# A change to a kernel

A Trainium2 kernel in raw Bass. Each change is traced through the code before it is run; then its result is given, and at the end why.

## The inputs

From the reference program:

~~~python
kernel_name = 'mk_cond_seq_d2_seqx_r4_0ed798'
~~~

The reference program's inputs, by name, type and shape:

~~~text
x: float32 [8, 512, 256]
itok_B_0_15: int32 [8]
itok_B_34_63: int32 [8]
fside_Bx16xSxS_0: float32 [8, 16, 512, 512]
mask_Bx1xSxS_bk0: bool [8, 1, 512, 512]
L0_cond_down_W: float32 [64, 256]
L0_cond_down_b: float32 [64]
L0_cond_up_W: float32 [256, 64]
L0_cond_up_b: float32 [256]
L0_cond_expert_W: float32 [16, 64, 64]
L0_cond_expert_b: float32 [16, 64]
L0_cond_domain_emb: float32 [16, 64]
L0_cond_ln_gamma: float32 [256]
L0_cond_ln_beta: float32 [256]
L1_cond_W_ada: float32 [256, 512]
L1_cond_b_ada: float32 [512]
L1_cond_Wq: float32 [256, 256]
L1_cond_bq: float32 [256]
L1_cond_Wk: float32 [256, 256]
L1_cond_bk: float32 [256]
L1_cond_Wv: float32 [256, 256]
L1_cond_bv: float32 [256]
L1_cond_Wo: float32 [256, 256]
L1_cond_bo: float32 [256]
L1_cond_W1: float32 [256, 1024]
L1_cond_b1: float32 [1024]
L1_cond_W2: float32 [1024, 256]
L1_cond_b2: float32 [256]
L1_cond_g2: float32 [256]
L1_cond_beta2: float32 [256]
~~~

## The kernel

This version passes the check below. Parts that the changes do not touch are left out, as marked.

~~~python
from contextlib import ExitStack
import numpy as np
import concourse.bass as bass
from concourse import mybir
F32 = mybir.dt.float32
BF16 = mybir.dt.bfloat16
I32 = mybir.dt.int32
U8 = mybir.dt.uint8
ALU = mybir.AluOpType
ACT = mybir.ActivationFunctionType
P = 128
B, S, D = 8, 512, 256
H, HD = 16, 16
A, E = 64, 16
F = 1024
EPS = 1e-5
CH = 256
NCH = B * S // CH
CT = D // P
FT = F // P
GH = 4
NG = H // GH
TI = 2 * H
# ... lines 24 to 29 stand in the diff
BIG = 3.0e38
K_SLOTS = 5
DVE_MOVES = (9, 11, 12, 14, 16, 18, 21, 24, 25, 26, 28)
LAST_DVE_MOVES = DVE_MOVES + (30,)
RUNS = [(0, 3, 1), (48, 3, 2), (96, 2, 0)]
PE_AT = dict(up=0.3, v=(1.0, 2.0), q=(8.6, 10.0), xt1=12.6, k=(15.6, 16.3), down=(24.3, 25.3),
             pv=(13.6, 21.6, 29.6, 5.6), spread=(22.3, 6.3))
ACT_AT = dict(q=(11.0, 12.3), widen=(18.3, 2.3), spread=(23.6, 7.0), k=(17.0, 18.0), xT1=14.0, gelu=26.6)
DVE_AT = dict(x1=1.6, st0=2.3, mv0=2.6, v=3.0, n1=4.0, n2=6.3, st1=7.0, mv1=7.6, m1=8.3, m2=10.6, q=(11.6, 13.0),
              k=(17.6, 18.6), recip=(17.6, 1.6), ctx=(24.6, 8.6))
SP_AT = dict(tail=1.0, x=3.0, q=13.6, stack=(17.0, 19.0, 26.0), mask=12.0, mod=12.3, xt=27.0, k=19.6,
             keys=(20.3, 22.0, 27.0))
POOL_AT = dict(rs0=6, rs1=8, xs=10, mask=16, rs2=16)
# ... lines 43 to 49 stand in the diff
TWO_PI = 2 * np.pi
C1 = 6.28125
C2 = float(np.round((TWO_PI - C1) * 2**21) / 2**21)
C3 = float(TWO_PI - C1 - C2)
MAGIC = 1.5 * 2.0**23
PI_IN = 3.1415925
def stages(i):
    return dict(attn=0 <= i < NCH, prev=1 <= i <= NCH, nxt=0 <= i + 1 < NCH, pre=0 <= i + 2 < NCH,
                qv=0 <= i + 1 < NCH, down=i % 2 == 1 and 0 <= i + 3 < NCH)
def mid_at(m):
    at = MID
    if m == NCH - 2:
        at = dict(wo=(10.0, 10.3), x2=11.6, st2=12.3, mv2=13.3, copy=14.0, hn=16.0, ht=17.3)
    if m == NCH - 1:
        at = dict(wo=(9.6, 10.0), x2=10.3, st2=10.6, mv2=11.0, copy=11.3, hn=12.0, ht=12.3)
    return absolute(at, m + 1)
def ffn_at(f):
    at, i = dict(FFN, hT=FFN["hT"] - TI), f + 2
    if f == NCH - 3:
        at = dict(at, w1=(0.3, 1.0, 2.0, 3.0, 5.0, 5.3, 10.6, 11.0), tanh=(2.3, 4.3, 7.0, 12.3),
                  gate=(3.3, 5.3, 8.0, 13.3), w2=(5.6, 8.0, 12.0, 15.3, 16.0, 16.6, 17.0, 18.0), out=19.3, store=20.0)
    if f == NCH - 2:
        i = f + 1
        at = dict(hT=18.3, w1=(19.0, 20.0, 20.3, 21.0, 24.0, 24.6, 25.0, 26.0), tanh=(21.3, 22.3, 25.6, 27.3),
                  gate=(22.3, 23.3, 26.3, 28.0), w2=(26.6, 27.0, 28.0, 29.0, 29.3, 29.6, 30.3, 31.3), out=32.3,
                  store=33.0)
    if f == NCH - 1:
        i = f + 1
        at = dict(hT=13.0, w1=(14.0, 14.3, 14.6, 15.0, 15.3, 15.6, 16.0, 16.3), tanh=(14.6, 15.3, 16.0, 16.6),
                  gate=(15.0, 15.6, 16.3, 17.0), w2=(17.3, 17.6, 18.0, 18.3, 18.6, 19.0, 19.3, 19.6), out=20.0,
                  store=21.0)
# ... lines 81 to 84 left out
def wait(eng, sem, value):
    if value <= 0:
        return
    eng.wait_ge(sem, value)
# ... lines 89 to 105 left out
def build(nc, x, x_t, t_tok, e_tok, bias, mask, downT, upT, up_b, experts, gamma, beta,
# ... lines 107 to 116 left out
    q_rows = q_d.rearrange("c m n (d e) t -> c m (n d) e t", e=8)
    k_rows = k_d.rearrange("c m n (d e) t -> c m (n d) e t", e=8)
    emb_d = dram("emb_rows", (B, 2 * D), F32)
    with ExitStack() as ctx:
# ... lines 121 to 126 left out
        ident = sb("ident", [P, P])
        down_w = sb("down_w", [P, CT, A])
        fold = sb("fold", [A + 1, B, D])
        wq_s = sb("wq_s", [P, CT, D])
        wk_s = sb("wk_s", [P, CT, D])
        wv_s = sb("wv_s", [P, CT, D])
        wo_s = sb("wo_s", [P, CT, D])
        w1_s = sb("w1_s", [P, CT, F])
        w2_s = sb("w2_s", [P, FT, D])
        gamma_r = sb("gamma_r", [P, D])
        beta_r = sb("beta_r", [P, D])
        bo_r = sb("bo_r", [P, D])
        bv_r = sb("bv_r", [P, D])
        b2_r = sb("b2_r", [P, D])
        vec = sb("vec", [P, 18])
# ... lines 142 to 146 left out
        stq = sb("stq", [P, H, CH], BF16)
        stk = sb("stk", [P, 2, H, CH], BF16)
# ... lines 149 to 158 left out
        qb = sb("qb", [P, 3, 2 * CH], BF16)
        kb = [sb(f"kb{n}", [P, 3, 2 * CH], BF16) for n in range(2)]
# ... lines 161 to 165 left out
        sums = sb("sums", [P, 2, H])
# ... lines 167 to 188 left out
        ew_t = pt0[0:A + 1, 2144:2144 + B * (A + 1)].rearrange("p (b o) -> p b o", b=B)
        ada_r = pt0[:, 2688:3200]
        emb_s = pt0[0:B, 3200:3712]
        sm = pt0[:, 3712:3968].rearrange("p (k n) -> p k n", n=2 * B)
# ... lines 193 to 195 left out
        b1_diag = spare[:, 0:F].rearrange("p (f n) -> p f n", n=P)
# ... lines 197 to 199 left out
        sc = [ps("sc0"), ps("sc1")]
        tp = [ps("tp0"), ps("tp1")]
        pv = ps("pv")
        la, lb, lc = ps("la"), ps("lb"), ps("lc")
        def norm_bank(a):
            return sc[0] if a == 1 else la
        def q_bank(c):
            return tp[0] if c == 0 else lb
        def v_bank(c):
            return tp[1] if c == 0 else lb
# ... lines 210 to 217 stand in the diff
            return hn if a == 1 else xm
        def w1_bank(f, p):
            banks = {NCH - 1: (lc, sc[0], sc[1], tp[0]), NCH - 2: (lc, lb, lc, lb), NCH - 3: (lc, lb, lc, lc)}
            return banks.get(f, (lc, lc, lc, lc))[p]
        def w1_fix_bank(half):
            return (lc, la)[half]
        def inverse_bank(ri):
            return sc[0] if ri == 2 * NCH - 1 else pv
        def tanh_of(f, p):
            return mask_f[:, p % 2, :] if f == NCH - 1 else th[:, :]
        names = """
            vec_in down_in ada_in up_in norm_in k_w_in q_w_in v_w_in b2_in wo_in ffn_w_in expert0_in experts_in
            idx_ready setup_act setup_chain eff0 eff emb_sum emb_ready emb_out turned0 turned spread0
            spread fold_sum folded scaled w1_parts p_w1_sums a_w1_scaled d_w1 mask_in mask_ready masked
            sc_ready smax probs pt_ready copied_v copied_a pv_done x_in x1_in xt_in p_down
# ... lines 233 to 239 stand in the diff
        stk_in = [sem(f"stk_in{g}") for g in range(NG)]
        k_out = [[sem(f"k_out{e}{m}") for m in range(2)] for e in range(2)]
        q0_out = sem("q0_out")
        block = ctx.enter_context(nc.Block())
        @block.sync
        def _(sp):
            def load(sem_name, pairs):
                for dst, src in pairs:
                    sp.dma_start(dst, src).then_inc(s[sem_name], 16)
            def load_bias(n):
                wait(sp, s["pt_ready"], 2 * (n - NB) + 2)
                i, hh = n // H, n % H
                sp.dma_start(bias_s[:, n % NB, :, :], bias_v[(i // 2) * H + head_of(hh), i % 2]
                             ).then_inc(bias_in[n % NB], 16)
            def load_mask(i):
                wait(sp, s["mask_ready"], i)
                sp.dma_start(mask_raw[:, :, :], mask_v[i // 2, i % 2]).then_inc(s["mask_in"], 16)
            def store_queries(c):
                sp.wait_ge(s["d_q"], c + 1)
# ... lines 259 to 261 left out
            def store_keys(c):
                sp.wait_ge(s["d_k"], c + 1)
# ... lines 264 to 269 left out
            def store_early_keys(c, m):
                if m == 0:
                    sp.wait_ge(s["half_lo"], c + 1)
                else:
                    sp.wait_ge(s["d_k"], c + 1)
                cols = slice(m * CH, (m + 1) * CH)
                sp.dma_start(k_d[c, m, 0:3].rearrange("n p t -> p n t"), kb[c][:, :, cols]).then_inc(k_out[c % 2][m], 16)
                sp.dma_start(k_d[c, m, 3:5].rearrange("n p t -> p n t"), kb[c][:, 0:2, cols]).then_inc(k_out[c % 2][m], 16)
            def load_queries(i, g):
                wait(sp, s["sc_ready"], TI * (i - 1) + TG * (g + 1))
                sp.wait_ge(s["q_out"], 32 * (i + 1))
                if i == 0:
                    sp.wait_ge(q0_out, 16)
                for row, parts, _ in RUNS:
                    n = parts * HD
                    sp.dma_start(stq[row:row + n, GH * g:GH * g + GH, :],
                                 q_rows[i, g % 2, 0:n, GH * (g // 2):GH * (g // 2) + GH, :]).then_inc(stq_in[g], 16)
            def load_half_keys(b, g, e):
                wait(sp, s["sc_ready"], TI * (2 * b - 1) + TG * (g + 1))
                sp.wait_ge(k_out[e][g % 2], 32 * (b + 1))
                for row, parts, k0 in RUNS:
                    n = parts * HD
                    sp.dma_start(stk[row:row + n, e, GH * g:GH * g + GH, :],
                                 k_rows[2 * b + e, g % 2, k0 * HD:k0 * HD + n, GH * (g // 2):GH * (g // 2) + GH, :]
                                 ).then_inc(stk_in[g], 16)
# ... lines 295 to 297 left out
            def load_x(a):
                wait(sp, s["d_x1"], 1 if a == 2 else a if a > 2 else 0)
                if a == 1:
                    sp.dma_start(outb[:, :].rearrange("p (j n) -> p j n", j=2), x_v[a]).then_inc(s["x1_in"], 16)
                else:
                    sp.dma_start(xin[:, :, :], x_v[a]).then_inc(s["x_in"], 16)
            def load_xt(b):
                wait(sp, s["p_down"], b)
                sp.dma_start(xT[:, :, :], xt_v[b]).then_inc(s["xt_in"], 16)
            def load_mod(b):
                sp.wait_ge(s["emb_out"], 16)
                sp.wait_ge(s["d_xm"], 2 * b)
                sp.dma_start(mod[:, :], emb_d[b:b + 1].to_broadcast([P, 2 * D])).then_inc(s["mod_in"], 16)
# ... lines 311 to 318 left out
            sp.wait_ge(s["idx_ready"], 1)
            load_expert(0, "expert0_in")
            load_x(0)
            load_x(1)
            load("ada_in", [(w_ada_s, w_ada.rearrange("(c p) n -> p c n", p=P)),
                            (ada_r, b_ada.to_broadcast([P, 2 * D]))])
            for b in range(1, B):
                load_expert(b, "experts_in")
            load_xt(1)
# ... lines 328 to 355 stand in the diff
                def steps(t, at):
# ... lines 357 to 362 stand in the diff
                            load_keys(i // 2, NG - 1)
                    if pre and a + 1 < NCH and t == AT["x"]:
                        load_x(a + 1)
                    if qv and t == AT["q"]:
                        store_queries(c)
                    if nxt and t in AT["stack"]:
                        load_queries(i + 1, AT["stack"].index(t))
# ... lines 370 to 379 left out
                    for f in range(max(0, i - 2), min(i, NCH)):
                        if at == ffn_at(f)["store"]:
                            sp.wait_ge(s["d_out"], f + 1)
                            sp.dma_start(out_v[f], outb[:, :].rearrange("p (j n) -> p j n", j=2)
                                         ).then_inc(s["out_out"], 16)
# ... lines 385 to 387 left out
            sp.wait_ge(s["out_out"], 16 * NCH)
        @block.gpsimd
        def _(pool):
            count = [0]
            def link(ins):
                count[0] += 1
# ... lines 394 to 399 stand in the diff
                n = H * i + hh
                pool.wait_ge(bias_in[n % NB], 16 * (n // NB + 1))
                pool.wait_ge(s["mask_ready"], i + 1)
                tile = bias_s[:, n % NB, :, :]
                pool.tensor_tensor(tile, mask_f[:, :, :], tile, ALU.subtract).then_inc(s["masked"], 1)
            def convert_mask(i):
                pool.wait_ge(s["mask_in"], 16 * (i + 1))
                wait(pool, s["masked"], H * i)
# ... lines 408 to 421 left out
            def residual(a):
                pool.wait_ge(s["d_xm"], a + 1)
                wait(pool, s["d_x2"], a - XR + 1)
                if a == 0:
                    pool.wait_ge(s["v_w_in"], 48)
                pool.tensor_tensor(xs[:, a % XR, :, :], rows_out(a)[:, :, :],
                                   bo_r[:, :].unsqueeze(1).to_broadcast([P, 2, D]), ALU.add).then_inc(s["g_xs"], 1)
            ok, bad = sm[:, 2, 0:B], sm[:, 3, 0:B]
            def effective(b0, b1):
# ... lines 431 to 436 left out
                link(pool.tensor_tensor(ew_fin[:, b0:b1, :], ident[0:A, 0:A].unsqueeze(1).to_broadcast([A, n, A]),
                                        badb, ALU.mult))
                pool.tensor_tensor(ew_t[0:A, b0:b1, A], ew_all[:, b0:b1, A], ew_all[:, b0:b1, A + 1], ALU.add
                                   ).then_inc(s["eff"], 1)
                pool.tensor_tensor(ew_fin[:, b0:b1, :], ew_fin[:, b0:b1, :], ew_all[:, b0:b1, 0:A], ALU.add
                                   ).then_inc(s["eff"], 1)
            inverse0(0)
            inverse0(1)
            effective(1, B)
# ... lines 446 to 455 stand in the diff
                for hh in range(H + 1):
                    if pre and hh == AT["rs0"]:
                        inverse0(a)
                    if pre and hh == AT["rs1"]:
                        inverse1(a)
                    if pre and hh == AT["xs"]:
                        residual(a)
                    if nxt and hh == AT["mask"]:
                        convert_mask(i + 1)
                    if i > 0 and hh == (9 if i == NCH - 1 else AT["rs2"]):
                        pool.wait_ge(s["d_mv2"], m + 1)
                        wait(pool, s["d_hn"], m)
                        rsqrt(mv2[:, :, 1], rs2[:, :]).then_inc(s["g_rs2"], 1)
                        pool.wait_ge(s["a_x2"], m + 1)
                        pool.wait_ge(s["b2_in"], 16)
# ... lines 471 to 477 stand in the diff
        def _(pe):
            def transposes(dst, src, done):
                for ct in range(CT):
                    for j in range(2):
                        last = pe.transpose(dst[:, ct * CH + j * P:ct * CH + (j + 1) * P],
                                            src[:, j, ct * P:(ct + 1) * P], ident[:, :])
                last.then_inc(s[done], 1)
            def adapter_down(b, ct):
                if ct == 0:
                    pe.wait_ge(s["xt_in"], 16 * (b + 1))
                    wait(pe, s["a_gelu"], b)
                last = pe.matmul(lc[0:A, :], down_w[:, ct, :], xT[:, ct, :], start=(ct == 0), stop=(ct == CT - 1))
                if ct == CT - 1:
                    last.then_inc(s["p_down"], 1)
            def adapter_up(a):
                pe.wait_ge(s["a_gelu"], a // 2 + 1)
# ... lines 494 to 520 left out
            def first_embedding():
                pe.wait_ge(s["ada_in"], 32)
                pe.wait_ge(s["emb0_ready"], 1)
                for j in range(2):
                    last = pe.matmul(lb[:, :], emb0[:, j, :], w_ada_s[:, j, :], start=(j == 0), stop=(j == 1))
                last.then_inc(s["emb0_sum"], 1)
            def embedding():
                pe.wait_ge(s["ada_in"], 32)
                pe.wait_ge(s["emb0_ready"], 1)
# ... lines 530 to 533 left out
            def turn_experts(b0, b1, done):
                for b in range(b0, b1):
                    last = pe.transpose(pv[0:A, b * A:(b + 1) * A], ew_fin[:, b, :], ident[0:A, 0:A])
                last.then_inc(s[done], 1)
            def early_parts(m):
                for what, w, c in (("k0", wk_s, 0), ("k1", wk_s, 1), ("q0", wq_s, 0)):
                    if m == 0 and what == "k0":
                        pe.wait_ge(s["k_w_in"], 16)
                        pe.wait_ge(s["a_xt1"], 1)
                        pe.wait_ge(s["folded"], 2)
                    if m == 0 and what == "k1":
                        pe.wait_ge(s["a_xt1"], 2)
                    if m == 0 and what == "q0":
                        pe.wait_ge(s["scaled"], 1)
                        pe.wait_ge(s["emb_ready"], 1)
                    for ct in range(CT):
                        last = pe.matmul(early_bank(what, m)[:, 0:CH], w[:, ct, m * P:(m + 1) * P],
                                         xT1[c][:, ct, :], start=(ct == 0), stop=(ct == CT - 1))
                    if m == 0:
# ... lines 553 to 558 stand in the diff
            pe.wait_ge(s["down_in"], 16)
            adapter_down(0, 0)
            adapter_down(0, 1)
            pe.wait_ge(s["eff0"], 1)
            turn_experts(0, 1, "turned0")
            pe.wait_ge(s["up_in"], 32)
            pe.wait_ge(s["spread0"], 1)
            fold_expert(0, tp[1], 0).then_inc(s["fold_sum"], 1)
            pe.wait_ge(s["folded"], 1)
            adapter_up(0)
# ... lines 569 to 574 stand in the diff
            fold_expert(1, tp[1], 1)
            for b in range(2, 4):
                fold_expert(b, sc[1], b % 2)
# ... lines 578 to 583 stand in the diff
            turn_rows(0)
# ... lines 585 to 598 stand in the diff
                def norm_steps(t):
                    if pre and t == AT["up"]:
                        wait(pe, s["a_xt1"], a)
                        wait(pe, s["d_out"], i - 2)
# ... lines 603 to 625 left out
                def shift_sums(half):
                    cols = slice(half * 512, (half + 1) * 512)
                    if half == 0:
                        pe.wait_ge(s["w1_parts"], 1)
                        pe.wait_ge(s["ffn_w_in"], 32)
                        pe.wait_ge(s["a_gelu"], 2)
# ... lines 632 to 639 left out
                def ffn_steps(f, at):
                    when = ffn_at(f)
                    if at in when["w1"]:
                        ft = when["w1"].index(at)
                        p = ft // 2
                        if ft == 0:
                            pe.wait_ge(s["a_hT"], f + 1)
                            pe.wait_ge(s["a_gelu"], min(B, 2 + i // 2))
                        if ft % 2 == 0 and w1_bank(f, p) is lc:
                            wait(pe, s["d_act"], 4 * f + (p - 1 if p > 1 and w1_bank(f, p - 1) is lb else p))
# ... lines 650 to 659 left out
                    if at in when["w2"]:
                        k = when["w2"].index(at)
                        j = k // 4
                        if k == 0:
                            pe.wait_ge(s["a_xt1"], min(i + 3, NCH))
                            wait(pe, s["d_out"], f)
# ... lines 666 to 668 left out
                        rows = la[:, j * D:(j + 1) * D]
# ... lines 670 to 672 left out
                        if k == 7:
                            last.then_inc(s["p_w2"], 1)
# ... lines 675 to 716 left out
                def steps(t, at):
# ... lines 718 to 724 left out
                    for g in range(NG):
                        if (prev if g == NG - 1 else attn) and t == AT["pv"][g]:
                            weigh(g)
                    for r in range(2):
                        if (prev if r else attn) and t == (4.0 if i == NCH else AT["spread"][r]):
                            spread_inverses(r)
# ... lines 731 to 738 stand in the diff
                def turn(n):
                    pe.wait_ge(s["probs"], n + 1)
                    wait(pe, s["copied_a" if on_act(n - 2) else "copied_v"], moved(n - 1, on_act(n - 2)))
                    for kt in range(KT):
                        last = pe.transpose(tp[n % 2][:, kt * P:(kt + 1) * P],
                                            bias_s[:, n // 2 % NB, n % 2, kt * P:(kt + 1) * P], ident[:, :])
                    last.then_inc(s["pt_ready"], 1)
                if i == 1:
                    pe.wait_ge(s["wo_in"], 16)
# ... lines 748 to 756 left out
        def _(act):
            def adapter_gelu(b):
                act.wait_ge(s["p_down"], b + 1)
                wait(act, s["p_up"], 2 * b)
                act.activation(h2[0:A, :], lc[0:A, :], ACT.Gelu, bias=vec[0:A, VEC["down_b"]:VEC["down_b"] + 1]
                               ).then_inc(s["a_gelu"], 1)
# ... lines 763 to 768 left out
            def queries(c, part):
# ... lines 770 to 776 left out
                else:
                    act.wait_ge(s["d_qr"], c + 1)
                    act.copy(qb[:, 1, :], q_bank(c)[:, :]).then_inc(s["a_q1"], 1)
            def keys(c, part):
# ... lines 781 to 789 left out
                else:
                    act.wait_ge(s["d_kr"], c + 1)
                    act.copy(kb[c % 2][:, 1, :], k_bank(c)[:, :]).then_inc(s["a_k1"], 1)
            def early_part(what, m, part):
                bank = early_bank(what, m)[:, 0:CH]
                dst = (qb if what == "q0" else kb[int(what[1])])[:, part, m * CH:(m + 1) * CH]
                u = ("k0", "k1", "q0").index(what) + 1
                if part == 0:
                    bias = nbq[:, m:m + 1] if what == "q0" else vec[:, VEC["bk"] + m:VEC["bk"] + m + 1]
                    if m == 0:
                        act.wait_ge(s["half_p"], u)
                        act.activation(dst, bank, ACT.Identity, bias=bias).then_inc(s["half_hi"], 1)
                    elif what == "q0":
                        act.wait_ge(s["p_q"], 1)
                        act.activation(dst, bank, ACT.Identity, bias=bias).then_inc(s["a_q0"], 1)
                    else:
                        act.wait_ge(s["p_k"], u)
                        act.activation(dst, bank, ACT.Identity, bias=bias).then_inc(s["a_k0"], 1)
                elif m == 0:
                    act.wait_ge(s["half_rest"], u)
                    act.copy(dst, bank).then_inc(s["half_mid"], 1)
                elif what == "q0":
                    act.wait_ge(s["d_qr"], 1)
                    act.copy(dst, bank).then_inc(s["a_q1"], 1)
                else:
                    act.wait_ge(s["d_kr"], u)
                    act.copy(dst, bank).then_inc(s["a_k1"], 1)
# ... lines 817 to 838 stand in the diff
            act.copy(fold[:, 4:6, :].rearrange("p b d -> p (b d)"), lb[0:A + 1, :])
            act.copy(fold[:, 6:8, :].rearrange("p b d -> p (b d)"), lc[0:A + 1, :]).then_inc(s["folded"], 1)
            copy_rows(0)
            copy_rows(1)
            early_part("k0", 0, 0)
            early_part("k1", 0, 0)
            early_part("k0", 0, 1)
            early_part("q0", 0, 0)
            early_part("k1", 0, 1)
            early_part("k0", 1, 0)
# ... lines 849 to 868 stand in the diff
                def norm_steps(t):
                    if qv and t in AT["q"]:
                        queries(c, AT["q"].index(t))
                    if pre and t in AT["k"]:
                        keys(a, AT["k"].index(t))
# ... lines 874 to 890 left out
                def mid_steps(m, at):
                    if at == mid_at(m)["copy"]:
                        act.wait_ge(s["d_mv2"], m + 1)
                        wait(act, s["d_out"], m - 1)
                        act.copy(x2s[m % 2][:, :], lb[:, :]).then_inc(s["a_x2"], 1)
                def steps(t, at):
                    norm_steps(t)
                    if i == 1 and t in W1_AT["scale"]:
                        ct = W1_AT["scale"].index(t)
                        act.wait_ge(s["p_w1_sums"], 2)
                        act.activation(w1_s[:, ct, :], w1_s[:, ct, :], ACT.Identity,
                                       scale=vec[:, VEC["g2"] + ct:VEC["g2"] + ct + 1]).then_inc(s["a_w1_scaled"], 1)
# ... lines 903 to 906 left out
                    for r in range(2):
                        if (prev if r else attn) and t == AT["widen"][r]:
# ... lines 909 to 911 left out
                            act.copy(rwide[:, :, :].rearrange("p j (h d) -> p j h d", d=HD),
                                     rinv[:, :, :].unsqueeze(3).to_broadcast([P, 2, 8, HD])).then_inc(s["a_wide"], 1)
                        if (prev if r else attn) and t == (4.3 if i == NCH else AT["spread"][r]):
# ... lines 915 to 917 left out
                            act.copy(rin[:, :], inverse_bank(ri)[:, CH:2 * CH]).then_inc(s["a_rin"], 1)
                def soften(t):
                    hh, j = t // 2, t % 2
# ... lines 921 to 924 left out
                    act.activation(tile, tile, ACT.Exp, bias=mx[:, t:t + 1], scale=-1.0,
                                   accum_out=sums[:, j, head_of(hh):head_of(hh) + 1]).then_inc(s["probs"], 1)
                def move(n):
                    act.wait_ge(s["pt_ready"], n + 1)
                    wait(act, s["pv_done"], n // TG - 1)
                    act.copy(pT[n // TG % 2][:, n // 2 % GH, :, (n % 2) * P:(n % 2 + 1) * P],
                             tp[n % 2][:, :].rearrange("p (k q) -> p k q", k=KT)).then_inc(s["copied_a"], 1)
# ... lines 932 to 937 left out
        def _(dve):
            counts = dict(setup_chain=0, pre_chain=0, mid_chain=0)
            def step(chain, ins):
                counts[chain] += 1
                ins.then_inc(s[chain], 1)
# ... lines 943 to 955 left out
            def angles():
                tf, q0, hi, lo, r, q1 = (sm[:, k, 0:B] for k in range(4, 10))
# ... lines 958 to 967 left out
            def turns_of_angles():
# ... lines 969 to 979 left out
                dve.tensor_scalar(sm[:, 11, :], arg, -PI_IN, PI_IN, ALU.max, ALU.min).then_inc(s["idx_ready"], 1)
            def gate_embedding():
# ... lines 982 to 988 left out
                last.then_inc(s["emb0_ready"], 1)
# ... lines 990 to 999 left out
            def modulation():
# ... lines 1001 to 1003 left out
                dve.tensor_tensor(emb_s[:, D:2 * D], tp[0][0:B, D:2 * D], ada_r[0:B, D:2 * D], ALU.add
                                  ).then_inc(s["emb_ready"], 1)
            def first_modulation():
                dve.wait_ge(s["emb0_sum"], 1)
# ... lines 1008 to 1010 left out
                dve.tensor_tensor(mod[:, D:2 * D], lb[:, D:2 * D], ada_r[:, D:2 * D], ALU.add).then_inc(s["mod_in"], 1)
            def shift_parts():
                su(dve.memset(ones, 1.0))
                su(dve.tensor_tensor(shift_c, vec[:, VEC["beta2"]:VEC["beta2"] + CT], vec[:, VEC["g2"]:VEC["g2"] + CT],
                                     ALU.subtract))
                for ct in range(CT):
                    su(dve.tensor_scalar(shift_w[:, ct, :], ones, shift_c[:, ct:ct + 1], None, ALU.mult))
            def row_stats(chain, rows, stats):
                after(chain)
                for j in range(2):
                    ins = dve.bn_stats(stats[:, j, :], rows[:, j * D:(j + 1) * D])
# ... lines 1022 to 1068 left out
            def shift(a):
# ... lines 1070 to 1075 left out
                scaled(norm_bank(a), lambda j: dst[:, j, :], lambda j: rs1[a % 2][:, j:j + 1],
                       ALU.mult, mod[:, D:2 * D], ALU.add).then_inc(s["d_xm"], 1)
            def query_parts(c, part):
# ... lines 1079 to 1086 left out
                else:
                    dve.wait_ge(s["a_q1"], c + 1)
                    dve.tensor_tensor(qb[:, 2, :], bank[:, :], qb[:, 1, :], ALU.subtract).then_inc(s["d_q"], 1)
# ... lines 1090 to 1102 left out
            def early_rest(what, m):
# ... lines 1104 to 1106 left out
                if m == 0:
                    dve.wait_ge(s["half_hi"], u)
# ... lines 1109 to 1114 left out
                last.then_inc(s["half_rest" if m == 0 else "d_qr" if what == "q0" else "d_kr"], 1)
            def early_low(what, m):
                bank, u = early_bank(what, m)[:, 0:CH], ("k0", "k1", "q0").index(what) + 1
                b, cols = qb if what == "q0" else kb[int(what[1])], slice(m * CH, (m + 1) * CH)
                if m == 0:
                    dve.wait_ge(s["half_mid"], u)
                elif what == "q0":
                    dve.wait_ge(s["a_q1"], 1)
                else:
# ... lines 1124 to 1135 stand in the diff
                                  bv_r[:, :].rearrange("p (h d) -> p h d", d=HD).unsqueeze(1).to_broadcast(
                                      [P, 2, H, HD]), ALU.add).then_inc(s["d_v"], 1)
            su(dve.memset(h2[A:A + 1, :], 1.0))
            su(dve.memset(ew_t[A:A + 1, :, 0:A], 0.0))
            su(dve.memset(ew_t[A:A + 1, :, A:A + 1], 1.0))
            dve.wait_ge(s["vec_in"], 64)
# ... lines 1142 to 1148 left out
            dve.tensor_copy(ew_t[0:A, 0, 0:A], pv[0:A, 0:A]).then_inc(s["spread0"], 1)
            dve.wait_ge(s["fold_sum"], 1)
            dve.tensor_copy(fold[:, 0, :], tp[1][0:A + 1, 0:D]).then_inc(s["folded"], 1)
# ... lines 1152 to 1172 left out
            early_rest("k0", 0)
            early_rest("k1", 0)
            early_low("k0", 0)
            early_rest("q0", 0)
            early_low("k1", 0)
            early_rest("k0", 1)
# ... lines 1179 to 1194 stand in the diff
                def norm_steps(t):
                    if pre and t == AT["x1"]:
                        add_residual(a)
                    if pre and t == AT["st0"]:
# ... lines 1199 to 1219 left out
                def mid_steps(m, at):
# ... lines 1221 to 1226 left out
                    if at == when["st2"]:
                        dve.wait_ge(s["d_x2"], m + 1)
                        row_stats("mid_chain", lb, st2)
                    if at == when["mv2"]:
                        mean_var("mid_chain", st2, mv2, "d_mv2")
                    if at == when["hn"]:
                        dve.wait_ge(s["g_rs2"], m + 1)
                        dve.wait_ge(s["a_x2"], m + 1)
                        wait(dve, s["p_ht"], m)
                        for j in range(2):
# ... lines 1237 to 1242 stand in the diff
                        cols = slice(half * 512, (half + 1) * 512)
                        dve.wait_ge(s["p_w1_sums"], half + 1)
                        dve.wait_ge(s["a_w1_scaled"], 2)
                        for ct in range(CT):
                            last = dve.scalar_tensor_tensor(out=w1_s[:, ct, cols], in0=w1_fix_bank(half)[:, :],
                                                            scalar=1.0 / D, in1=w1_s[:, ct, cols], op0=ALU.mult,
                                                            op1=ALU.add)
                        last.then_inc(s["d_w1"], 1)
                def ffn_steps(f, at):
                    when = ffn_at(f)
                    if at in when["gate"]:
                        p = when["gate"].index(at)
                        dve.wait_ge(s["a_th"], 4 * f + p + 1)
                        wait(dve, s["p_w2"], f)
                        dve.scalar_tensor_tensor(out=act_s[:, 2 * p:2 * p + 2, :].rearrange("p c n -> p (c n)"),
                                                 in0=tanh_of(f, p), scalar=1.0, in1=w1_bank(f, p)[:, :], op0=ALU.add,
                                                 op1=ALU.mult).then_inc(s["d_act"], 1)
                    if at == when["out"]:
                        dve.wait_ge(s["p_w2"], f + 1)
                        dve.wait_ge(s["g_x2"], f + 1)
                        wait(dve, s["out_out"], 16 * f)
                        dve.scalar_tensor_tensor(out=outb[:, :], in0=la[:, :], scalar=0.5, in1=x2s[f % 2][:, :],
                                                 op0=ALU.mult, op1=ALU.add).then_inc(s["d_out"], 1)
                def invert_sums(r):
# ... lines 1267 to 1269 left out
                    dve.reciprocal(rinv[:, :, :], sums[:, :, 8 * r:8 * r + 8]).then_inc(s["d_recip"], 1)
                def divide(r):
                    ri = 2 * (i - r) + r
                    dve.wait_ge(s["pv_done"], 2 * ri + 2)
                    dve.wait_ge(s["a_rin"], ri + 1)
                    wait(dve, s["p_wo"], i - r)
# ... lines 1276 to 1281 stand in the diff
                        if (prev if r else attn) and t == AT["recip"][r]:
                            invert_sums(r)
                        if (prev if r else attn) and t == AT["ctx"][r]:
                            divide(r)
# ... lines 1286 to 1289 left out
                def find_max(t):
                    n = H * i + t // 2
                    dve.wait_ge(s["sc_ready"], TI * i + t + 1)
# ... lines 1293 to 1298 left out
                def move(n):
                    dve.wait_ge(s["pt_ready"], n + 1)
                    wait(dve, s["pv_done"], n // TG - 1)
                    dve.tensor_copy(pT[n // TG % 2][:, n // 2 % GH, :, (n % 2) * P:(n % 2 + 1) * P],
                                    tp[n % 2][:, :].rearrange("p (k q) -> p k q", k=KT)).then_inc(s["copied_v"], 1)
# ... lines 1304 to 1362 left out
~~~

## The check

Each version is built for the chip and then run in the instruction-level simulator with its race detector on. The run must end, and the outputs must be finite and agree with the reference within bounds. A version can fail by a data race, a semaphore race, a deadlock, NaN or inf, wrong values, a read of memory that it has not written, or a refusal by the build. The simulator fills memory that was never written with NaN and refuses most reads of bytes that still belong to an earlier tile. The race detector takes semaphore waits and drains, with what follows from them, as order. Queue order serves between TensorE's matmuls and transposes, except in the row-tile case below; on another engine it does not order a compute instruction's write after an earlier compute instruction's read, whatever the distance. It also counts as data races, when nothing orders them, two engines on one PSUM bank and 32-partition quadrant, reads included; two matmuls from different row tiles of one tiling mode into one bank and quadrant; and two Pool instructions in which different Q7 cores both read or both write the same 16 partitions, the cores being counted from each operand's start partition. A wait on an engine's compute instruction covers its earlier compute instructions. Most reads of SBUF or PSUM bytes last written under another tensor's name are refused, padding included.

## Change 1, to the kernel above

~~~diff
--- before.py
+++ after.py
@@ -24,6 +24,7 @@
 TG = 2 * GH
 KT = S // P
 LAG = 3
+PARTS = dict(q=(0, 1, 2, 0, 1, 2, 0, 1), k=(1, 2, 0, 2, 0, 1, 0, 1))
 NB = 8
 XR = 4
 MASKED = 1e30
@@ -43,7 +44,7 @@
 MID = dict(wo=(21.0, 21.6), x2=22.6, st2=23.6, mv2=24.3, copy=25.0, hn=27.0, ht=28.6)
 FFN = dict(hT=30.0, w1=(3.0, 4.0, 8.0, 9.0, 13.0, 13.6, 17.6, 18.3), tanh=(5.0, 9.6, 14.3, 19.0),
            gate=(6.0, 10.3, 15.3, 19.6), w2=(19.0, 20.0, 23.6, 24.6, 25.6, 26.0, 27.0, 28.0), out=29.6, store=31.0)
-W1_AT = dict(sums=(18.0, 19.0), scale=(20.3, 21.3), lift=(22.0, 23.0))
+W1_AT = dict(parts=(19.0, 20.3, 21.0), sums=(18.0, 19.0), scale=(20.3, 21.3), lift=(22.0, 23.0))
 GATE = 1.702 / 2
 LAST = NCH
 VEC = {"bq": 0, "bk": 2, "g2": 4, "beta2": 6, "b1": 8, "down_b": 16, "freq": 17}
@@ -210,8 +211,24 @@
         def k_bank(c):
             return sc[1] if c == 1 else lb
         def early_bank(what, m):
-            return {("k0", 0): lb, ("k1", 0): sc[1], ("q0", 0): tp[0],
-                    ("k0", 1): la, ("k1", 1): sc[0], ("q0", 1): pv}[what, m]
+            return {("k0", 0): tp[0], ("k1", 0): pv, ("q0", 0): tp[1],
+                    ("k0", 1): la, ("k1", 1): sc[0], ("q0", 1): tp[0]}[what, m]
+        def pick(what, part, h):
+            at = slice(P * (part % 2), P * (part % 2 + 1))
+            if what == "k":
+                return stk[:, 0, 12 + h, at] if part < 2 else stk[:, 1, 12 + h, 0:P]
+            return stq[:, 12 + h, at] if part < 2 else stk[:, 1, 12 + h, P:2 * P]
+        def picks(what, part):
+            at = slice(P * (part % 2), P * (part % 2 + 1))
+            if what == "k":
+                tile = stk[:, 0, 12:16, at] if part < 2 else stk[:, 1, 12:16, 0:P]
+            else:
+                tile = stq[:, 12:16, at] if part < 2 else stk[:, 1, 12:16, P:2 * P]
+            return tile.rearrange("p h (s d) -> p h s d", d=HD)
+        def stack_bank(what, h):
+            if what == "k":
+                return (lb, lc)[h % 2][:, :]
+            return (sc[1], pv)[h % 2][:, CH * (h // 2):CH * (h // 2 + 1)]
         def rows_in(a):
             return outb[:, :] if a == 1 else xin[:, :, :].rearrange("p j n -> p (j n)")
         def rows_out(a):
@@ -233,7 +250,7 @@
             a_gelu p_up d_x1 d_mv0 g_rs0 mod_in d_mv1 g_rs1 d_xm p_xt1 a_xt1 p_q p_k a_q0 a_q1 a_k0 a_k1
             d_qr d_kr d_q d_k p_v d_v g_xs q_out pre_chain mid_chain pool_chain
             d_recip a_wide p_rin a_rin d_ctx p_wo d_x2 a_x2 d_mv2 g_rs2 d_hn p_ht a_hT g_x2 p_w1 a_th d_act
-            p_w2 d_out out_out eff_parts emb0_ready emb0_sum half_p half_hi half_rest half_mid half_lo""".split()
+            p_w2 d_out out_out eff_parts emb0_ready emb0_sum half_p half_hi half_rest half_mid half_lo picks_ready p_stack a_stack d_stack""".split()
         s = {n: sem(n) for n in names}
         bias_in = [sem(f"bias_in{n}") for n in range(NB)]
         stq_in = [sem(f"stq_in{g}") for g in range(NG)]
@@ -328,28 +345,24 @@
             load_mask(0)
             for n in range(4):
                 load_bias(n)
+            load("wo_in", [(wo_s[:, :, :], wo.rearrange("(c p) n -> p c n", p=P))])
+            for n in range(4, NB):
+                load_bias(n)
+            load_x(2)
+            load("b2_in", [(b2_r[:, :], b2.to_broadcast([P, D]))])
+            load("ffn_w_in", [(w1_s[:, :, :], w1.rearrange("(c p) n -> p c n", p=P)),
+                             (w2_s[:, :, :], w2.rearrange("(c p) n -> p c n", p=P))])
             sp.wait_ge(s["emb_ready"], 1)
             load("emb_out", [(emb_d, emb_s)])
             store_early_keys(0, 0)
             store_early_keys(1, 0)
-            load_half_keys(0, 0, 0)
-            load_half_keys(0, 0, 1)
-            load_x(2)
             store_early_keys(0, 1)
             store_early_keys(1, 1)
             load_keys(0, 1)
             load_queries(0, 1)
             load_mod(1)
-            load_bias(4)
-            load_bias(5)
             load_keys(0, 2)
             load_queries(0, 2)
-            load("b2_in", [(b2_r[:, :], b2.to_broadcast([P, D]))])
-            load_bias(6)
-            load_bias(7)
-            load("wo_in", [(wo_s[:, :, :], wo.rearrange("(c p) n -> p c n", p=P))])
-            load("ffn_w_in", [(w1_s[:, :, :], w1.rearrange("(c p) n -> p c n", p=P)),
-                             (w2_s[:, :, :], w2.rearrange("(c p) n -> p c n", p=P))])
             def body(i, attn, prev, nxt, pre, qv, down):
                 a, c = i + 2, i + 1
                 AT = SP_AT
@@ -357,6 +370,8 @@
                     n = H * i + int(t) // 2 + 5
                     if t % 2 == 0 and NB <= n < NCH * H:
                         load_bias(n)
+                    if i == 0 and t == AT["tail"]:
+                        sp.wait_ge(s["sc_ready"], 1)
                     if attn and t == AT["tail"]:
                         load_queries(i, NG - 1)
                         if i % 2 == 0:
@@ -394,6 +409,14 @@
                 ins.then_inc(s["pool_chain"], 1)
                 pool.wait_ge(s["pool_chain"], count[0])
             link(pool.memset(powc[:, :], -0.5))
+            link(pool.memset(stq[:, 12:16, :], 0.0))
+            link(pool.memset(stk[:, :, 12:16, :], 0.0))
+            pool.wait_ge(s["vec_in"], 64)
+            rows = ident[:, :].rearrange("p (d e) -> p e d", e=8)[:, 0:GH, :]
+            for what in ("k", "q"):
+                for slot in range(8):
+                    ins = pool.tensor_copy(picks(what, PARTS[what][slot])[:, :, slot, :], rows)
+            ins.then_inc(s["picks_ready"], 1)
             for b in range(2):
                 link(pool.memset(v_all[b][:, :, :], 0.0))
             def mask_head(i, hh):
@@ -446,10 +469,12 @@
             convert_mask(0)
             inverse1(0)
             inverse1(1)
-            mask_head(0, 0)
-            mask_head(0, 1)
+            for hh in range(3):
+                mask_head(0, hh)
             residual(0)
             residual(1)
+            for hh in range(3, NB):
+                mask_head(0, hh)
             def body(i, attn, prev, nxt, pre, qv, down):
                 a, m = i + 2, i - 1
                 AT = POOL_AT
@@ -471,7 +496,7 @@
                         rows = x2s[m % 2][:, :].rearrange("p (j n) -> p j n", j=2)
                         pool.tensor_tensor(rows, rows, b2_r[:, :].unsqueeze(1).to_broadcast([P, 2, D]), ALU.add
                                            ).then_inc(s["g_x2"], 1)
-                    if attn and hh < H and H * i + hh > 1:
+                    if attn and hh < H and H * i + hh >= NB:
                         mask_head(i, hh)
             each_iteration(body)
         @block.tensor
@@ -553,6 +578,15 @@
                         last.then_inc(s["half_p"], 1)
                     else:
                         last.then_inc(s["p_q" if what == "q0" else "p_k"], 1)
+            def stack(h):
+                for c in range(2):
+                    for part in range(3):
+                        pe.matmul(stack_bank("k", h)[:, c * CH:(c + 1) * CH], pick("k", part, h),
+                                  kb[c][:, part, 0:CH], start=(part == 0), stop=(part == 2))
+                for part in range(3):
+                    last = pe.matmul(stack_bank("q", h), pick("q", part, h), qb[:, part, 0:CH],
+                                     start=(part == 0), stop=(part == 2))
+                last.then_inc(s["p_stack"], 1)
             def fold_expert(b, bank, j):
                 return pe.matmul(bank[0:A + 1, j * D:(j + 1) * D], ew_t[:, b, :], up_w, start=True, stop=True)
             pe.wait_ge(s["vec_in"], 64)
@@ -569,6 +603,8 @@
             adapter_up(1)
             first_embedding()
             embedding()
+            adapter_down(1, 0)
+            adapter_down(1, 1)
             pe.wait_ge(s["eff"], 2)
             turn_experts(1, B, "turned")
             pe.wait_ge(s["spread"], 1)
@@ -578,6 +614,7 @@
             pe.wait_ge(s["mod_in"], 1)
             for b in range(4, 6):
                 fold_expert(b, lb, b % 2)
+            pe.wait_ge(s["a_gelu"], 2)
             for b in range(6, 8):
                 last = fold_expert(b, lc, b % 2)
             last.then_inc(s["fold_sum"], 1)
@@ -585,14 +622,22 @@
             turn_rows(1)
             early_parts(0)
             early_parts(1)
+            pe.wait_ge(s["picks_ready"], 1)
+            pe.wait_ge(s["half_lo"], 3)
+            stack(0)
+            stack(1)
             pe.wait_ge(s["v_w_in"], 48)
             values(0, 0)
             values(0, 1)
-            adapter_down(1, 0)
-            adapter_down(1, 1)
+            for h in range(2, GH):
+                pe.wait_ge(s["a_stack"], h - 1)
+                pe.wait_ge(s["d_stack"], h - 1)
+                stack(h)
             pe.wait_ge(s["d_k"], 2)
             pe.wait_ge(s["d_q"], 1)
             pe.wait_ge(s["d_v"], 1)
+            pe.wait_ge(s["a_stack"], GH)
+            pe.wait_ge(s["d_stack"], GH)
             def body(i, attn, prev, nxt, pre, qv, down):
                 a, c = i + 2, i + 1
                 AT = PE_AT
@@ -731,8 +776,9 @@
                 def score(t):
                     hh, j = t // 2, t % 2
                     if t % TG == 0:
-                        pe.wait_ge(stq_in[hh // GH], 48 * (i + 1))
-                        pe.wait_ge(stk_in[hh // GH], 96 * (i // 2 + 1))
+                        g = hh // GH
+                        wait(pe, stq_in[g], 48 * (i + (1 if g else 0)))
+                        wait(pe, stk_in[g], 96 * (i // 2 + (1 if g else 0)))
                     wait(pe, s["smax"], TI * i + t - 1)
                     pe.matmul(sc[t % 2][:, :].rearrange("p (e k) -> p e k", e=2), stq[:, hh, j * P:(j + 1) * P],
                               stk[:, :, hh, :], start=True, stop=True).then_inc(s["sc_ready"], 1)
@@ -817,22 +863,31 @@
             def load(sem_name, pairs):
                 for dst, src in pairs:
                     act.dma_start(dst, src).then_inc(s[sem_name], 16)
+            def move_stack(what, h):
+                act.wait_ge(s["p_stack"], h + 1)
+                if what == "k":
+                    ins = act.copy(stk[:, :, h, :], stack_bank("k", h).rearrange("p (c t) -> p c t", c=2))
+                else:
+                    ins = act.copy(stq[:, h, :], stack_bank("q", h))
+                ins.then_inc(s["a_stack"], 1)
             act.wait_ge(s["vec_in"], 64)
             load("norm_in", [(gamma_r[:, :], gamma.to_broadcast([P, D])), (beta_r[:, :], beta.to_broadcast([P, D]))])
-            load("k_w_in", [(wk_s[:, :, :], wk.rearrange("(c p) n -> p c n", p=P))])
-            load("q_w_in", [(wq_s[:, :, :], wq.rearrange("(c p) n -> p c n", p=P))])
-            load("v_w_in", [(wv_s[:, :, :], wv.rearrange("(c p) n -> p c n", p=P)),
-                            (bo_r[:, :], bo.to_broadcast([P, D])), (bv_r[:, :], bv.to_broadcast([P, D]))])
             adapter_gelu(0)
             act.wait_ge(s["idx_ready"], 2)
             act.activation(sm[:, 12, :], sm[:, 11, :], ACT.Sin).then_inc(s["setup_act"], 1)
             act.wait_ge(s["setup_act"], 1)
             act.activation(sm[:, 13, :], sm[:, 12, :], ACT.Exp, scale=-1.0).then_inc(s["setup_act"], 1)
-            act.wait_ge(s["turned"], 1)
-            act.copy(ew_t[0:A, 1:B, 0:A], pv[0:A, A:B * A].rearrange("p (b o) -> p b o", o=A)).then_inc(s["spread"], 1)
+            load("k_w_in", [(wk_s[:, :, :], wk.rearrange("(c p) n -> p c n", p=P))])
+            load("q_w_in", [(wq_s[:, :, :], wq.rearrange("(c p) n -> p c n", p=P))])
+            load("v_w_in", [(wv_s[:, :, :], wv.rearrange("(c p) n -> p c n", p=P)),
+                            (bo_r[:, :], bo.to_broadcast([P, D])), (bv_r[:, :], bv.to_broadcast([P, D]))])
             act.wait_ge(s["q_w_in"], 16)
             wqf = wq_s[:, :, :].rearrange("p c n -> p (c n)")
             act.activation(wqf, wqf, ACT.Identity, scale=-0.25).then_inc(s["scaled"], 1)
+            adapter_gelu(1)
+            act.wait_ge(s["turned"], 1)
+            act.copy(ew_t[0:A, 1:B, 0:A], pv[0:A, A:B * A].rearrange("p (b o) -> p b o", o=A)).then_inc(s["spread"], 1)
+            act.activation(sm[:, 13, :], sm[:, 12, :], ACT.Exp, scale=-1.0)
             act.wait_ge(s["fold_sum"], 2)
             act.copy(fold[:, 1, :], tp[1][0:A + 1, D:2 * D])
             act.copy(fold[:, 2:4, :].rearrange("p b d -> p (b d)"), sc[1][0:A + 1, :])
@@ -849,20 +904,18 @@
             early_part("q0", 0, 1)
             early_part("k1", 1, 0)
             early_part("k0", 1, 1)
+            move_stack("k", 0)
+            early_part("q0", 1, 0)
+            early_part("k1", 1, 1)
+            move_stack("q", 1)
+            early_part("q0", 1, 1)
+            move_stack("k", 2)
+            move_stack("q", 3)
             act.wait_ge(s["half_lo"], 3)
             act.dma_start(q_d[0, 0].rearrange("n p t -> p n t"), qb[:, :, 0:CH]).then_inc(q0_out, 16)
-            early_part("q0", 1, 0)
-            early_part("k1", 1, 1)
-            early_part("q0", 1, 1)
             act.wait_ge(s["d_q"], 1)
             for n in (slice(0, 2), slice(2, 3)):
                 act.dma_start(q_d[0, 1, n].rearrange("n p t -> p n t"), qb[:, n, CH:2 * CH]).then_inc(s["q_out"], 16)
-            act.wait_ge(q0_out, 16)
-            for row, parts, _ in RUNS:
-                act.dma_start(stq[row:row + parts * HD, 0:GH, :], q_rows[0, 0, 0:parts * HD, 0:GH, :]
-                              ).then_inc(stq_in[0], 16)
-            adapter_gelu(1)
-            act.activation(sm[:, 13, :], sm[:, 12, :], ACT.Exp, scale=-1.0)
             def body(i, attn, prev, nxt, pre, qv, down):
                 a, c = i + 2, i + 1
                 AT = ACT_AT
@@ -1124,12 +1177,19 @@
                     dve.wait_ge(s["a_k1"], u)
                 dve.tensor_tensor(b[:, 2, cols], bank, b[:, 1, cols], ALU.subtract
                                   ).then_inc(s["half_lo" if m == 0 else "d_q" if what == "q0" else "d_k"], 1)
+            def move_stack(what, h):
+                dve.wait_ge(s["p_stack"], h + 1)
+                if what == "k":
+                    ins = dve.tensor_copy(stk[:, :, h, :], stack_bank("k", h).rearrange("p (c t) -> p c t", c=2))
+                else:
+                    ins = dve.tensor_copy(stq[:, h, :], stack_bank("q", h))
+                ins.then_inc(s["d_stack"], 1)
             def values(c):
                 b = c // 2
                 dve.wait_ge(s["p_v"], c + 1)
                 wait(dve, s["pv_done"], 2 * NG * (b - 1))
                 if c == 0:
-                    dve.wait_ge(s["pool_chain"], 3)
+                    dve.wait_ge(s["pool_chain"], 5)
                 dst = v_all[b % 2][:, 2 * (c % 2):2 * (c % 2) + 2, HD:].rearrange("p j (h e) -> p j h e", e=2 * HD)
                 dve.tensor_tensor(dst[:, :, :, 0:HD],
                                   v_bank(c)[:, :].rearrange("p (j h d) -> p j h d", j=2, d=HD),
@@ -1179,16 +1239,15 @@
             early_low("q0", 0)
             early_rest("k1", 1)
             early_low("k0", 1)
+            move_stack("q", 0)
             early_rest("q0", 1)
             early_low("k1", 1)
+            move_stack("k", 1)
             early_low("q0", 1)
+            move_stack("q", 2)
+            move_stack("k", 3)
             dve.wait_ge(s["v_w_in"], 48)
             values(0)
-            shift_parts()
-            for ft in range(FT):
-                ins = dve.tensor_scalar(b1_diag[:, ft, :], ident[:, :], vec[:, VEC["b1"] + ft:VEC["b1"] + ft + 1],
-                                        None, ALU.mult)
-            ins.then_inc(s["w1_parts"], 1)
             def body(i, attn, prev, nxt, pre, qv, down):
                 a, c = i + 2, i + 1
                 AT = DVE_AT
@@ -1237,6 +1296,16 @@
                             last = dve.tensor_scalar(hn[:, j, :], lb[:, j * D:(j + 1) * D], mv2[:, j, 0:1],
                                                      rs2[:, j:j + 1], ALU.subtract, ALU.mult)
                         last.then_inc(s["d_hn"], 1)
+                def w1_parts(t):
+                    if t == W1_AT["parts"][0]:
+                        shift_parts()
+                    if t in W1_AT["parts"][1:]:
+                        half = W1_AT["parts"].index(t) - 1
+                        for ft in range(4 * half, 4 * half + 4):
+                            ins = dve.tensor_scalar(b1_diag[:, ft, :], ident[:, :],
+                                                    vec[:, VEC["b1"] + ft:VEC["b1"] + ft + 1], None, ALU.mult)
+                        if half == 1:
+                            ins.then_inc(s["w1_parts"], 1)
                 def w1_steps(t):
                     if t in W1_AT["lift"]:
                         half = W1_AT["lift"].index(t)
@@ -1276,6 +1345,8 @@
                     dve.tensor_tensor(ctxn[:, r, :], pv[:, 0:CH], rin[:, :], ALU.mult).then_inc(s["d_ctx"], 1)
                 def steps(t, at):
                     norm_steps(t)
+                    if i == 0:
+                        w1_parts(t)
                     if i == 1:
                         w1_steps(t)
                     for r in range(2):
~~~

### Trace

1. Hunks in order.
- Constants: adds `PARTS`, and `W1_AT["parts"]=(19.0, 20.3, 21.0)`.
- `early_bank`: new PSUM map; new views `pick`/`picks` in `stq[:,12:16]`, `stk[:,:,12:16]`; `stack_bank` on lb, lc, sc[1], pv.
- Semaphores: `picks_ready p_stack a_stack d_stack`.
- SP setup: wo, bias 4..7, x(2), b2 and ffn loads move before the `emb_ready` wait; group-0 key loads are removed. SP body: a `sc_ready` wait at the tail of i=0.
- Pool: two linked memsets, 16 copies, mask heads 0..7 in setup, body guard `>= NB`.
- PE: `stack`, `adapter_down(1, …)` earlier, an `a_gelu` wait, new waits before the body, `score` counts.
- ACT: weight loads later, `adapter_gelu(1)` and the dummy Exp earlier, `move_stack`, group-0 query loads removed.
- DVE: `move_stack`, `pool_chain` 3→5, `w1_parts` moved into body i=0.

2. Do the selection matrices pick the right rows? `rows[p,h,d] = ident[p, 8d+h]`, so column 16·slot+d of the pick for head h takes source row 8d+h. The DRAM route gave `(d e)` with e=8 and, for g=0, e=h and m=0: the same row. Query slots under RUNS are parts 0,1,2 / 0,1,2 / 0,1, equal to `PARTS["q"]`. Stored key slots are 0,1,2,0,1; k0=1,2,0 gives 1,2,0 / 2,0,1 / 0,1, equal to `PARTS["k"]`. Each output row has one nonzero product over the three parts, so the values are preserved.

3. Do picks overlap each other? Key parts 0,1 fill `stk[:,0,12+h,0:256]`, key part 2 `stk[:,1,12+h,0:128]`, query part 2 `stk[:,1,12+h,128:256]`, query parts 0,1 `stq[:,12+h,:]`. They are disjoint, and both memsets are linked before the copies. All operands start at partition 0, so each Q7 core stays on its own partitions. The last copy's `picks_ready` covers the earlier ones. Chain count: powc, stq, stk, v_all 0, v_all 1 = 5, which DVE now waits for. Which load fills ident is left out; it is not decided here.

4. Are picks overwritten too soon? `load_queries(0,3)` and the group-3 keys follow `sp.wait_ge(s["sc_ready"], 1)`. The first score is issued on PE after every stack, and matmuls complete in program order as the Trainium skill's TensorE page states. Closed.

5. DMA counts. For g=0, i=0 the score waits are 0 and skipped; i=1 expects `stq_in[0]` 48 from three loads; i=2 expects `stk_in[0]` 96 from two times three loads. For i=0 PE has instead waited `a_stack` 4 (k0,q1,k2,q3) and `d_stack` 4 (q0,k1,q2,k3). Counts agree.

6. Bank reuse between stacks. stack(0): lb and sc[1] low half. stack(1): lc and pv low half. stack(2) reuses lb and sc[1] after `a_stack`≥1 (k0) and `d_stack`≥1 (q0). stack(3) reuses lc and pv after `a_stack`≥2 (q1) and `d_stack`≥2 (k1). Each bank's reader is done. Before stack(0), `half_lo`≥3 frees pv from ("k1",0). Closed.

7. Adapter move. `adapter_down(1,0)` needs `xt_in` 32, whose load needs only `p_down` 1. It writes lc; ACT's gelu(1) waits `p_down` 2 and `p_up` 2, both issued earlier by PE. PE's new `a_gelu` 2 wait precedes the lc folds. No cycle. The dummy Exp rewrites `sm[:,13]` after `turned`, which PE signals after waiting `emb0_ready`, so the gate's reads before that signal are ordered. Later readers, if any, lie in left-out lines.

8. SP order. `load_x(2)` waits `d_x1` 1, as before; biases 4..7 have a threshold ≤0 and bring no wait. `load_bias(8)` in the body comes at t=6. Pool heads 3..7 come after the residuals, then 8 onward in the body, so `masked` still counts in order. Whether w1_s or bias slots 4..7 share bytes with setup tensors is left out.

9. Now the new `early_bank`. The m=0 banks are tp[0], pv, tp[1]; the m=1 banks are la, sc[0], tp[0]. Is ("k0",0) finished with tp[0] before ("q0",1) writes it? The old map had six different banks: lb, sc[1], tp[0], la, sc[0], pv.
PE issues `early_parts(0)` then `early_parts(1)`. The waits inside are all of the form `if m == 0 and what == …`; for m=1 there is none, and the diff adds none:
- k0,0: tp[0], `half_p`=1
- k1,0: pv, `half_p`=2
- q0,0 after `scaled` 1 and `emb_ready` 1: tp[1], `half_p`=3
- k0,1: la; k1,1: sc[0]
- q0,1: tp[0] with `start=(ct == 0)`.

10. Who still uses tp[0] from k0,0? ACT part 0 reads it after `half_p` 1 and gives `half_hi`; DVE `early_rest("k0", 0)` takes its turn and gives `half_rest`; ACT `act.copy(dst, bank)` reads it and gives `half_mid`; DVE `early_low("k0", 0)` reads `bank` in `tensor_tensor(b[:, 2, cols], bank, …)` and gives `half_lo`=1. PE waits for `half_lo` only afterwards: `pe.wait_ge(s["half_lo"], 3)` follows both `early_parts` calls.

11. Could another wait imply that order? `scaled` comes from ACT's wqf activation, issued before ACT's first early part. `emb_ready` comes from DVE `modulation`, whose result says nothing about ACT's reading of k0. `folded` 2 and `a_xt1` 1 precede the k0,0 matmul's own result, and every read of that result needs `half_p` 1; `a_xt1` 2 comes from ACT's `copy_rows(1)`, issued before ACT's first early part. So no wait reached by PE before q0,1 follows the k0,0 reads. The function is printed whole, so no hidden wait sits inside it.
The accesses are PE write against ACT and DVE reads of the same bytes, same bank and quadrants: a data race and a bank conflict. Four steps must pass between ACT and DVE while PE issues a handful of matmuls, so the bank may well be overwritten in fact too.

12. A related place: DVE `modulation` reads tp[0] for the embedding and gives `emb_ready`. PE waits for it only at q0,0, while k0,0 now writes tp[0] earlier. The relative DVE order is partly left out, so this is only a possible second race.

13. Deadlock check of the remainder. ACT's `move_stack("k", 0)` needs `p_stack` 1, which needs `half_lo` 3; ACT's three mids and DVE's three lows all come earlier in their queues. stack(2) needs only the first move on each engine. No cycle appears.

14. Weighing: the selection data, counts and stack bank reuse close. The ungated rewrite of tp[0] by ("q0",1) against readers of ("k0",0) is unordered on every schedule and is met early in setup. Any wrong keys would be its consequence, so the race should be reported first.

Verdict before the run: it fails with a data race (chance of passing: 4 in 100).

### Result

The version failed with a data race.

~~~text
PsumBankConflict: PSUM bank conflict (core 0): PE WRITE(tp0) and the earlier DVE READ(tp0) both use PSUM bank 2, partitions 0-31, and nothing orders them: the earlier instruction is DVE instruction #78 and engine PE is only synchronized with DVE instructions through #76.
Prior Instruction I-12880 : DVE TensorTensor out=[dt.float32@pT0_set+3456:[[4096, 8], [1, 256]]] in=[dt.float32@tp0_set+256:[[512, 8], [1, 256]], dt.float32@pT0_set+2944:[[4096, 8], [1, 256]]] op=AluOpType.add  update:S[emb_ready]++1
Current Instruction I-2851 :  PE Matmult wait:S[folded]>=2 out=[dt.float32@tp0_set:[[512, 128], [1, 256]]] in=[dt.float32@xT10_set:[[512, 128], [1, 256]], dt.float32@wk_s_set:[[512, 128], [1, 128]]] start_tensor_calc=True stop_tensor_calc=False tile_size=(128, 128) tile_position=(0, 0) 
~~~

## Trying a fix

Step 12 found it: DVE #78 is `modulation` reading tp0 and raising `emb_ready`; PE's `("k0", 0)` matmul overwrites tp0 knowing DVE only through #76. Steps 9 to 11 name the second slip, `("q0", 1)` reusing tp0. Moving `("k0", 0)` back to `lb` cures both.

~~~diff
--- before.py
+++ after.py
@@ -212,5 +212,5 @@
             return sc[1] if c == 1 else lb
         def early_bank(what, m):
-            return {("k0", 0): tp[0], ("k1", 0): pv, ("q0", 0): tp[1],
+            return {("k0", 0): lb, ("k1", 0): pv, ("q0", 0): tp[1],
                     ("k0", 1): la, ("k1", 1): sc[0], ("q0", 1): tp[0]}[what, m]
         def pick(what, part, h):
~~~

In `lb` the k0 part has its old waits, and `half_lo` 3 covers its readers before `stack(0)` writes `lb`. `("q0", 1)` is then the first early part in tp0, behind the `emb_ready` wait of `("q0", 0)`. No count changes. The remaining risk is a fault that this one hid: the earlier loads into w1_s and the bias slots, or the later `w1_parts`, may share bytes with left-out setup tensors. Chance of passing: 80 in 100.

The patched version passed the check.

The pass confirms that the moved bank leaves no reported conflict; the patched version was not run on a chip. It cures the fault with no added wait, giving up one entry of the change's new bank map. By the printed code, two waits on PE would also order both pairs: `emb_ready` before `("k0", 0)` and `half_lo` 1 before `("q0", 1)`. The second slip was reported by no run, so its mending is not proven apart.

## Why change 1 failed

The deciding rule, one engine per PSUM bank and quadrant at a time, is in the check and on the Trainium skill's PSUM page. Before the change, `("q0", 0)` was tp[0]'s first early part, behind its own `emb_ready` wait. That page measured TensorE writes against VectorE reads at disjoint columns raising `PSUM_COLLISION` with wrong data, so a chip is exposed whenever the accesses coincide (not run).

The trace in hindsight. The forecast of a data race was right, but its leading cause was not the reported one: step 14 rests on `("q0", 1)`. Step 12 had the reported pair and left it "only a possible second race": the printed `emb_ready` increment and PE's missing wait pointed to it, the left-out DVE order kept it open, and the message settles it as real.

Step 14's claim that the race on the rewrite by `("q0", 1)` "should be reported first" is false: the k0,0 matmul comes earlier on PE and was reported. Its "Any wrong keys would be its consequence" is too strong as well: a disturbed read in `modulation` would reach `emb_s`, and `load_mod` brings those values into the `mod` that `shift` uses for later rows. The step 9 to 11 race is real by the code, though no run shows it; the patched version removes both. Its pass supports the closures of steps 5, 6, 8 and 13 in the simulator.

To carry over. When a change gives a matmul result another PSUM bank, list that bank's earlier readers and writers on every other engine, in the same quadrants and at any columns. Check that waits, direct or through another engine, order them before the bank's new first write; a wait at the branch that used to own the bank may now come too late.
